# A change to a kernel

A Trainium2 kernel in Tile. Each change is traced through the code before it is run; then its result is given, and at the end why.

## The inputs

The reference program's inputs, by name, type and shape:

~~~text
x: float32 [4, 256, 64, 64]
L0_conv_w_qkv: float32 [512, 256]
L0_conv_bn1_gamma: float32 [512]
L0_conv_bn1_beta: float32 [512]
L0_conv_rel_emb: float32 [32, 127]
L0_conv_bn2_gamma: float32 [48]
L0_conv_bn2_beta: float32 [48]
L0_conv_bn3_gamma: float32 [512]
L0_conv_bn3_beta: float32 [512]
L1_conv_weight: float32 [256, 256, 3, 3]
L1_conv_alpha: float32 [1]
L1_conv_bias: float32 [256]
L2_conv_w1: float32 [128, 128, 3, 3]
L2_conv_w2: float32 [128, 128, 3, 3]
L2_conv_g1: float32 [128]
L2_conv_b1: float32 [128]
L2_conv_g2: float32 [256]
L2_conv_b2: float32 [256]
L2_conv_g3: float32 [128]
L2_conv_b3: float32 [128]
L3_conv_weight: float32 [64, 64, 3, 3]
L3_conv_alphas: float32 [1, 16]
L3_conv_betas: float32 [1, 16]
L3_conv_bias: float32 [256]
~~~

## The kernel

This version passes the check below. Parts that the changes do not touch are left out, as marked.

~~~python
from contextlib import ExitStack
import numpy as np
import concourse.bass as bass
import concourse.tile as tile
from concourse import mybir
from concourse._compat import with_exitstack
F32 = mybir.dt.float32
BF16 = mybir.dt.bfloat16
AF = mybir.ActivationFunctionType
ALU = mybir.AluOpType
AX = mybir.AxisListType
PSUM = bass.MemoryType.PSUM
DRAM = bass.MemoryType.DRAM
P = 128
B = 4
C = 256
HW = 4096
NB = 8
W = 64
G = 16
GP = 8
BN_EPS = 1e-5
GN_EPS = 1e-5
V_BN1G, V_BN1B, V_BN3G, V_BN3B = 0, 4, 8, 12
V_L1B, V_G1, V_B1, V_G2, V_B2, V_G3, V_B3, V_L3B, V_EVEN, V_N = 16, 18, 19, 20, 22, 24, 25, 26, 28, 29
M_ID, M_GRP, M_GRPS, M_ALL, M_TKC, M_KTC, M_SHUF, M_ODD, M_N = 0, 1, 2, 3, 4, 6, 8, 9, 10
GROUPS = [0, 1, 2, 3, 8, 9, 10, 11, 4, 5, 6, 7, 12, 13, 14, 15]
@with_exitstack
def network(ctx: ExitStack, tc, x, wqkv, relm, relt, relw, relv, counts, masks, vecs, rowv, ab, w1, l2w1, l2w2, l3w, mats, out):
    nc = tc.nc
    dram = ctx.enter_context(tc.tile_pool(name="dram", bufs=1, space=DRAM))
    const = ctx.enter_context(tc.tile_pool(name="const", bufs=1))
    keep = ctx.enter_context(tc.tile_pool(name="keep", bufs=1))
    def scratch(name, shape):
        return dram.tile(shape, F32, name=name, tag=name)
# ... lines 36 to 44 left out
    bk_d = [dram.tile([P, 2, 3, 4 * 3 * 64], BF16, name=f"bk_d{i}", tag=f"bk_d{i}") for i in range(2)]
    mt = const.tile([P, M_N, P], F32, name="mt")
    nc.sync.dma_start(out=mt, in_=mats)
    ident = mt[:, M_ID, :]
    vec = const.tile([P, V_N], F32, name="vec")
    nc.sync.dma_start(out=vec, in_=vecs)
    row = const.tile([P, 97], F32, name="row")
    nc.sync.dma_start(out=row, in_=rowv.partition_broadcast(P))
    msk = const.tile([P, G], F32, name="msk")
    nc.sync.dma_start(out=msk, in_=masks)
    abt = const.tile([P, 16], F32, name="abt")
    for h in range(2):
        nc.sync.dma_start(out=abt[64 * h : 64 * h + 64, :], in_=ab[h].partition_broadcast(64))
    def pool(stack, name, bufs=1, space=None, side=None):
        kw = {"space": space} if space is not None else {}
        return stack.enter_context(tc.tile_pool(name=name, bufs=bufs, side=side, reuse_waits="tile", **kw))
    uid = [0]
    def fresh(base):
        uid[0] += 1
        return f"{base}_{uid[0]}"
    def small(pool, shape, base="sm"):
        name = fresh(base)
        return pool.tile(shape, F32, name=name, tag=name)
    def inv_std(pool, var, eps, shape):
        t = small(pool, shape)
        nc.vector.tensor_scalar(t, var, eps, None, ALU.add)
        nc.scalar.activation(t, t, AF.Sqrt)
        r = small(pool, shape)
        nc.vector.reciprocal(r, t)
        return r
    def over_partitions(pool, psp, mean, var, own, spread, k):
        ps = psp.tile([P, 4, k], F32, name=fresh("pst"), tag="pst")
# ... lines 77 to 82 left out
        for m in spread:
            gm = small(pool, [P, k])
            gv = small(pool, [P, k])
            pm = psp.tile([P, 4, k], F32, name=fresh("pst"), tag="pst")
# ... lines 87 to 92 left out
    def bn_affine(pool, mean, var, gamma, beta, k):
        r = inv_std(pool, var, BN_EPS, [P, k])
        s = small(keep, [P, k])
        nc.vector.tensor_tensor(s, r, gamma, ALU.mult)
        c = small(keep, [P, k])
        nc.vector.tensor_tensor(c, mean, s, ALU.mult)
        nc.vector.tensor_tensor(c, beta, c, ALU.subtract)
        return s, c
    def load_shuffled(dst, src, t, step=P):
        for par in range(2):
            r = par * step + 64 * t
            nc.sync.dma_start(out=dst[par:P:2, :], in_=src[r : r + 64, :])
    def kernel_rows(u, w, a, c):
        v = nc.vector
        v.tensor_scalar(u[:, 0], w[:, 0], 0.25, None, ALU.mult)
        v.tensor_copy(u[:, 5], w[:, 2])
        v.tensor_tensor(a, w[:, 0], w[:, 2], ALU.add)
        v.tensor_tensor(u[:, 1], a, w[:, 1], ALU.add)
        v.tensor_tensor(u[:, 2], a, w[:, 1], ALU.subtract)
        v.tensor_scalar(u[:, 1:3], u[:, 1:3], -1.0 / 6, None, ALU.mult)
        v.scalar_tensor_tensor(c, w[:, 2], 4.0, w[:, 0], ALU.mult, ALU.add)
        v.scalar_tensor_tensor(u[:, 3], w[:, 1], 2.0, c, ALU.mult, ALU.add)
        v.scalar_tensor_tensor(u[:, 4], w[:, 1], -2.0, c, ALU.mult, ALU.add)
        v.tensor_scalar(u[:, 3:5], u[:, 3:5], 1.0 / 24, None, ALU.mult)
    bqh = ctx.enter_context(ExitStack())
    bqp = pool(bqh, "b_q", 5, side="right")
    with ExitStack() as ph:
# ... lines 120 to 127 left out
        psp = pool(ph, "a_ps", 2, PSUM)
        pst = pool(ph, "a_pst", 1, PSUM)
        wt = wp.tile([P, 2, 512], F32, name="wt")
        nc.sync.dma_start(out=wt, in_=wqkv.rearrange("(t p) o -> p t o", p=P))
        st1 = sp.tile([P, 2, B * NB, 6], F32, name="st1")
        mx = sp.tile([P, 2, B], F32, name="mx")
        def normalised(b):
# ... lines 135 to 137 left out
            for half in range(2):
                for t in range(2):
                    xt = xp_.tile([P, HW // 2], F32, name=f"xa_{b}_{t}_{half}", tag="xa")
# ... lines 141 to 152 left out
        psv = pst.tile([P, C], F32, name="psv", tag="psv")
        squares = []
        def add_squares():
            b, m, sq = squares.pop(0)
            for j in range(2):
                a = 2 * (m % 2) + j
                nc.tensor.matmul(
                    psv[32 * a : 32 * a + 32, :], lhsT=mt[:, M_ALL, 0:32], rhs=sq[:, j, :],
                    start=(b == 0 and m < 2), stop=(b == B - 1 and m >= 2 * NB - 2), tile_position=(0, 32 * a),
                )
        pieces = [(t, dx) for t in range(2) for dx in range(3)]
        sizes = sp.tile([P, len(pieces)], F32, name="sizes")
        delta = sp.tile([P, 2], F32, name="delta")
        def weights_1(i, name):
            w = kp.tile([P, 3, C], F32, name=f"{name}_{i}", tag="w")
            nc.sync.dma_start(out=w, in_=w1[i])
            return w
        def threshold():
            for i in range(len(pieces)):
                nc.vector.tensor_reduce(
                    sizes[:, i : i + 1], weights_1(i, "wa").rearrange("p a o -> p (a o)"), AX.X, ALU.add,
                    apply_absolute_value=True,
                )
            s = small(sp, [P, 1])
            nc.vector.tensor_reduce(s, sizes, AX.X, ALU.add)
            ps = pst.tile([P, 1], F32, name="pdelta", tag="pst")
            nc.tensor.matmul(ps, lhsT=mt[:, M_ALL, :], rhs=s, start=True, stop=True)
            nc.vector.tensor_scalar(delta[:, 0:1], ps, 1.0 / (2 * 9 * C), 0.7, ALU.mult, ALU.mult)
            nc.vector.tensor_scalar(delta[:, 1:2], delta[:, 0:1], -1.0, None, ALU.mult)
        def ternary(i):
            t, dx = pieces[i]
            w = weights_1(i, "wb")
            alpha = row[:, 96:97]
            up = kp.tile([P, 3, C], F32, name=f"up_{i}", tag="up")
            nc.vector.tensor_scalar(up, w, delta[:, 0:1], alpha, ALU.is_gt, ALU.mult)
            nc.vector.tensor_scalar(w, w, delta[:, 1:2], alpha, ALU.is_lt, ALU.mult)
            nc.vector.tensor_tensor(w, up, w, ALU.subtract)
            u = kp.tile([P, 6, C], F32, name=f"u1_{i}", tag="u")
            kernel_rows(u, w, up[:, 0], up[:, 1])
            nc.sync.dma_start(out=u1_d[:, t, dx], in_=u)
        ready = normalised(0)
        for b in range(B):
            xs, gm, rs = ready
            qs = [qp.tile([P, 8, 8, 64], F32, name=f"qs{t}_{b}", tag="qs") for t in range(2)]
            for k in range(NB):
                xg = gp_.tile([P, 2, 512], F32, name=f"xg_{b}_{k}", tag="xg")
# ... lines 199 to 203 left out
                for o in range(2):
                    ps = psp.tile([P, 8, 64], F32, name=f"po_{b}_{k}_{o}", tag="po", bufs=3)
# ... lines 206 to 215 left out
                if k % 2 == 0:
                    vs = vp.tile([P, C, 8], F32, name=f"vs_{b}_{k}", tag="vs")
                for half in range(2):
                    pv = psp.tile([P, 2, C], F32, name=f"pv_{b}_{k}_{half}", tag="pv")
# ... lines 220 to 228 left out
                    sq = jp.tile([P, 2, C], F32, name=f"vq_{b}_{k}_{half}", tag="vq")
# ... lines 230 to 258 left out
        pm = pst.tile([P, 4, 2], F32, name="pm", tag="pst")
# ... lines 260 to 278 left out
    def spread_scales(sp, psp, xs, order, tag="pst"):
        ps = psp.tile([P, 2, G], F32, name=fresh(tag), tag=tag)
# ... lines 281 to 294 left out
    with ExitStack() as ph:
# ... lines 296 to 304 left out
        rm = rp.tile([P, 120, 8], F32, name="rm")
        nc.sync.dma_start(out=rm, in_=relm)
        et = rp.tile([64, 8, P], F32, name="et")
        nc.sync.dma_start(out=et, in_=relt)
        tb = rp.tile([P, 8, P], F32, name="tb")
        rsum = rp.tile([P, 8], F32, name="rsum")
        for a in range(8):
            ps = psq.tile([P, P], F32, name=f"ptb_{a}", tag="pq")
            nc.tensor.matmul(ps, lhsT=et[:, a, :], rhs=et[:, a, :], start=True, stop=True)
            nc.vector.scalar_tensor_tensor(tb[:, a, :], ps, 8.0, mt[:, M_GRP, :], ALU.mult, ALU.mult)
            ps = psq.tile([P, 1], F32, name=f"prs_{a}", tag="pq")
# ... lines 316 to 324 left out
        acc = sp.tile([P, 2, GP, B * 8], F32, name="acc")
        esum = sp.tile([P, 2, G, B], F32, name="esum")
        def projections(j):
            b, s = divmod(j, 4)
            q = bqp.tile([P, 4, 8, 64], F32, name=f"qb_{j}", tag="qb")
# ... lines 330 to 340 left out
        def term_sums(j, q, step, prods):
            b, s = divmod(j, 4)
            gs = slice(4 * s, 4 * s + 4)
            if step == 0:
                m = jp.tile([P, 4, 8], F32, name=f"m_{j}", tag="m")
# ... lines 346 to 348 left out
                prods.append(jp.tile([P, 4, 8, 64], F32, name=f"pr_{j}", tag="pr", bufs=1))
            for a in (2 * step, 2 * step + 1):
                ps = psq.tile([P, 4, 64], F32, name=f"ptq_{j}_{a}", tag="pq")
# ... lines 352 to 357 left out
        def position_terms(q, ts, gp, nb, jh, name):
            pds = [psd.tile([P, 4, 32, 8], F32, name=f"pd_{name}_{t}_{jh}", tag="pd") for t in range(2)]
# ... lines 360 to 378 left out
        def product(ts, o, k, col, gp, name):
            ps = psq.tile([P, 8, 64], F32, name=f"pq_{name}_{k}", tag="pq")
# ... lines 381 to 394 left out
        wr = kp.tile([P, 9, 64], F32, name="wr")
        for h in range(2):
            nc.sync.dma_start(out=wr[64 * h : 64 * h + 64], in_=l3w)
        def weights_3(t, dx):
            src = wr.rearrange("p (a d) o -> p a d o", d=3)[:, :, dx, :]
            e = kp.tile([P, 4, 3, 64], F32, name=f"ew_{t}_{dx}", tag="ew")
            w = kp.tile([P, 3, C], F32, name=f"w3_{t}_{dx}", tag="w3")
# ... lines 402 to 409 left out
            u = kp.tile([P, 6, C], F32, name=f"u3_{t}_{dx}", tag="u3")
# ... lines 411 to 413 left out
        def weights_2(i, g):
            w = kp.tile([P, 9, 64], F32, name=f"w2_{i}_{g}", tag="w2")
# ... lines 416 to 421 left out
            u = kp.tile([P, 4, 3 * 64], F32, name=f"u2_{i}_{g}", tag="u2")
            t = kp.tile([P, 3 * 64], F32, name=f"t2_{i}_{g}", tag="t2")
# ... lines 424 to 430 left out
            parts = kp.tile([P, 3, 4 * 3 * 64], BF16, name=f"k2_{i}_{g}", tag="k2")
# ... lines 432 to 456 left out
        for b in range(B):
            for gp in range(GP):
# ... lines 459 to 462 left out
                o = op.tile([P, 32, 64, 2], F32, name=f"o_{b}_{gp}", tag="o")
                for nb in range(2):
                    ts = [tp_.tile([P, 16, 64, 2], F32, name=f"t{t}_{b}_{gp}_{nb}", tag=f"t{t}") for t in range(2)]
# ... lines 466 to 488 left out
        for h in range(2):
            rows = slice(64 * h, 64 * h + 64)
            ps = pss.tile([P, 2, GP], F32, name=f"pmq_{h}", tag="pmq")
# ... lines 492 to 495 left out
            ps = pss.tile([P, 2, G], F32, name=f"pme_{h}", tag="pme")
# ... lines 497 to 509 left out
        def term_scales(coef):
            xs = []
            m = small(sp, [P, 2, G])
            nc.vector.tensor_tensor(m, coef, msk.unsqueeze(1).to_broadcast([P, 2, G]), ALU.mult)
            own = small(sp, [P, 2])
            nc.vector.tensor_reduce(own, m, AX.X, ALU.add)
            for t in range(2):
                v = small(sp, [P, 2])
                nc.vector.tensor_tensor(v, xs1[t], own[:, t : t + 1].to_broadcast([P, 2]), ALU.mult)
                xs.append(v)
            return spread_scales(sp, pss, xs, M_KTC)
# ... lines 521 to 534 left out
    st3 = cp.tile([P, 2, 2, B * NB, 6], F32, name="st3")
# ... lines 536 to 544 left out
    vb = [rp.tile([P, 2, 4, 32, 8], F32, name=f"vb{m}") for m in range(4)]
# ... lines 546 to 548 left out
    pt = pp.tile([P, 32, 4 * 64 * 2 + 16], F32, name="pt")[:, :, 0 : 4 * 64 * 2].rearrange(
        "p i (a n b) -> p i a n b", a=4, b=2
    )
    rb = pp.tile([P, 32, 64, 2], F32, name="rb")
    rw = cp_.tile([P, 2, 127], F32, name="rw")
    nc.sync.dma_start(out=rw, in_=relw)
    ve = cp_.tile([P, W, 32], F32, name="ve")
# ... lines 556 to 559 left out
    cnt = cp_.tile([P, 2, 16, 32], F32, name="cnt")
# ... lines 561 to 563 left out
    def attention(general, good):
        scale_e = se if general else seq
        def load_values(u, m):
            b, th = units[u]
            for r in range(2):
                for h in range(2):
                    nc.scalar.dma_start(
                        out=vb[m][64 * r : 64 * r + 64, h, :, 16 * r : 16 * r + 16, :]
                        .rearrange("p a c m -> p a (c m)"),
                        in_=vt_d[b][m, r, 64 * h : 64 * h + 64, 4 * th : 4 * th + 4]
                        .rearrange("p a c m -> p a (c m)"),
                    )
        qts = {}
        def terms(u, m):
            b, th = units[u]
            q = qp.tile([P, 8, 2, 64], F32, name=f"qc_{b}_{th}_{m}_{general}", tag="qc")
# ... lines 580 to 590 left out
        def scores(u, k):
# ... lines 592 to 595 left out
            si = ip.tile([P, 4, 4, P], F32, name=f"si_{b}_{th}_{k}_{general}", tag="si")
# ... lines 597 to 600 left out
            es = [
                pse.tile([P, 2, 4, 64, 2], F32, name=f"e_{b}_{th}_{k}_{y}_{general}", tag="e") for y in range(2)
# ... lines 603 to 627 left out
        def shifted(u, k):
            for i in range(4 * k, 4 * k + 4):
                for a in range(4):
                    s = pt[:, i, a].rearrange("p n b -> p (n b)")
                    ps = pso.tile([P, P], F32, name=f"sh_{u}_{i}_{a}", tag="o")
                    nc.tensor.transpose(ps, s, ident)
                    m = wp.tile([P, 2], F32, name=f"mx_{u}_{i}_{a}", tag="mx")
                    nc.vector.tensor_reduce(m, ps.rearrange("p (r j) -> p r j", r=2), AX.X, ALU.max)
                    mb = wp.tile([P, 2, 64], F32, name=f"mb_{u}_{i}_{a}", tag="mb")
                    nc.vector.tensor_copy(mb, m.unsqueeze(2).to_broadcast([P, 2, 64]))
                    ps = pso.tile([P, P], F32, name=f"sm_{u}_{i}_{a}", tag="o")
                    nc.tensor.matmul(ps, lhsT=mb.rearrange("p r j -> p (r j)"), rhs=ident, start=True, stop=True)
                    nc.vector.tensor_tensor(s, s, ps, ALU.subtract)
        def exponentials(u, k):
            b, th = units[u]
            for a in range(4):
                gp = 4 * th + a
                s = pt[:, 4 * k : 4 * k + 4, a].rearrange("p i n b -> p i (n b)")
                if general:
                    nc.scalar.activation(s, s, AF.Exp)
                else:
                    nc.scalar.activation(s, s, AF.Exp, scale=s2q[:, gp : gp + 1])
        dens = {}
        def sums(u, k):
            h = k // 4
            if k % 4 == 0:
                dens[u, h] = psn.tile([P, P], F32, name=f"den_{u}_{h}_{general}", tag="den")
            for i in range(4 * (k % 4), 4 * (k % 4) + 4):
                for a in range(4):
                    nc.tensor.matmul(
                        dens[u, h][32 * a : 32 * a + 32], lhsT=ones[:, i, :],
                        rhs=pt[:, 16 * h + i, a].rearrange("p n b -> p (n b)"),
                        start=(i == 0), stop=(i == 15), tile_position=(0, 32 * a),
                    )
        def reciprocals(u, h):
            rd = wp.tile([P, P], F32, name=f"rd_{u}_{h}_{general}", tag="rd")
            nc.vector.reciprocal(rd, dens[u, h])
            if not general:
                for op_, lim in ((ALU.is_ge, 1e-20), (ALU.is_le, 1e20)):
                    w = wp.tile([P, P], F32, name=f"ok_{u}_{h}_{lim}", tag="ok")
                    nc.gpsimd.tensor_scalar(w, rd, lim, None, op_)
                    nc.gpsimd.tensor_tensor(good, good, w, ALU.mult)
            for y in range(2):
                ps = pse.tile([P, 8, P], F32, name=f"pr_{u}_{h}_{y}_{general}", tag="e")
                for i in range(8):
                    for a in range(4):
                        rows = slice(32 * a, 32 * a + 32)
                        nc.tensor.matmul(
                            ps[rows, i, :], lhsT=pick[rows, 8 * y + i, :], rhs=rd[rows, :],
                            start=True, stop=True, tile_position=(32 * a, 32 * a),
                        )
                c = 16 * h + 8 * y
                nc.scalar.copy(rb[:, c : c + 8].rearrange("p i n b -> p i (n b)"), ps)
        def values(u, k):
            ps = pso.tile([P, 8, 64], F32, name=f"pa_{u}_{k}_{general}", tag="o")
            for m in range(8):
                n = 8 * k + m
                for a in range(4):
                    nc.tensor.matmul(
                        ps[32 * a : 32 * a + 32, m, :], lhsT=vb[n // 16][:, n % 2, a, :, n // 2 % 8],
                        rhs=pt[:, :, a, n, :], start=True, stop=True, tile_position=(0, 32 * a),
                    )
            return ps
        def values_out(u, k, ps):
            b, th = units[u]
            o = wp.tile([P, 8, 32, 2], F32, name=f"o0_{u}_{k}_{general}", tag="o0")
            nc.vector.tensor_tensor(
                o, ps.rearrange("p n (a b) -> p n a b", b=2),
                rb[:, :, 8 * k : 8 * k + 8, :].rearrange("p a n b -> p n a b"), ALU.mult,
            )
            of = o.rearrange("p n a b -> p (n a b)")
            nc.vector.bn_stats(st3[:, th, 0, b * NB + k, :], of)
            nc.scalar.dma_start(out=at_d[0][b][bass.ts(th, P), bass.ts(k, 512)], in_=of)
        o1s = {}
        def embedded(u, k):
            ps = pso.tile([P, 4, 64, 2], F32, name=f"pe_{u}_{k}_{general}", tag="o")
            for m in range(8):
                i = 8 * k + m
                for a in range(4):
                    nc.tensor.matmul(
                        ps[32 * a : 32 * a + 32, m // 2, :, m % 2], lhsT=ve[:, 63 - i, :],
                        rhs=pt[:, i // 2, a, :, i % 2], start=True, stop=True, tile_position=(0, 32 * a),
                    )
            if k == 0:
                o1s[u] = op.tile([P, 64, 32, 2], F32, name=f"o1_{u}_{general}", tag="o1")
# ... lines 713 to 716 left out
        def embedded_out(u):
            b, th = units[u]
            of = o1s[u].rearrange("p n a b -> p (n a b)")
            for k in range(NB):
                nc.vector.bn_stats(st3[:, th, 1, b * NB + k, :], of[:, bass.ts(k, 512)])
            nc.scalar.dma_start(out=at_d[1][b][bass.ts(th, P), :], in_=of)
        def next_scores(u, k):
            scores(u, k)
            if general:
                shifted(u, k)
            exponentials(u, k)
            if k > 1:
                sums(u, k - 2)
            if k == 6:
                reciprocals(u, 0)
# ... lines 732 to 751 left out
        def last_unit():
            u = len(units) - 1
            for k in range(NB):
                embedded(u, k)
            embedded_out(u)
            for k in range(NB):
                values_out(u, k, values(u, k))
        return last_unit
    good = cp.tile([P, P], F32, name="good")
# ... lines 761 to 766 left out
    ps = pso.tile([P, 1], F32, name="pbad", tag="o")
    nc.tensor.matmul(ps[0:1], lhsT=bad, rhs=mt[:, M_ALL, 0:1], start=True, stop=True)
    count = cp.tile([1, 1], mybir.dt.int32, name="count")
    nc.vector.tensor_copy(count, ps[0:1])
    lost = nc.values_load(count[0:1, 0:1], min_val=0, max_val=P)
    with tc.If(lost > 0):
        attention(True, None)
    last_unit()
    def value_norm(th, two, psp):
        mv3 = small(keep, [P, 2])
        nc.vector.bn_aggr(mv3, st3[:, th, two].rearrange("p k s -> p (k s)"))
        var, gam = mv3[:, 1:2], vec[:, V_BN3G + 2 * th + two : V_BN3G + 2 * th + two + 1]
        if two == 0:
            sv = s1[:, 2 + th : 3 + th]
            nc.vector.tensor_tensor(var, var, sv, ALU.mult)
            nc.vector.tensor_tensor(var, var, sv, ALU.mult)
            g = small(keep, [P, 1])
            nc.vector.tensor_tensor(g, gam, sv, ALU.mult)
            gam = g
        prm = small(keep, [P, 2])
        r = inv_std(keep, var, BN_EPS, [P, 1])
        nc.vector.tensor_tensor(prm[:, 0:1], r, gam, ALU.mult)
        nc.vector.tensor_tensor(prm[:, 1:2], mv3[:, 0:1], prm[:, 0:1], ALU.mult)
        beta = vec[:, V_BN3B + 2 * th + two : V_BN3B + 2 * th + two + 1]
        nc.vector.tensor_tensor(prm[:, 1:2], beta, prm[:, 1:2], ALU.subtract)
        ps = psp.tile([P, 2], F32, name=f"pprm{th}{two}", tag="pst")
        nc.tensor.matmul(ps, lhsT=mt[:, M_SHUF, :], rhs=prm, start=True, stop=True)
        res = small(keep, [P, 2])
        nc.vector.tensor_copy(res, ps)
        return res
    cph.close()
    cih.close()
    def norm_stats(pool, psp, mv, ts, own, tag):
        ((gm, gv),) = over_partitions(pool, psp, mv[:, ts, 0], mv[:, ts, 1], own, [own], ts.stop - ts.start)
        return gm, inv_std(pool, gv, GN_EPS, [P, ts.stop - ts.start])
    def input_rows(v, pad):
# ... lines 803 to 816 left out
    def output_rows(psp, op, u, vs, co, xh, bias, name, order):
        ms = [None] * 6
        c, sm = [None, None], [None, None]
        def product(k, t, first, last):
            if first:
                ms[k] = psp.tile([P, 8, 64], F32, name=f"{name}_{k}", tag="conv")
            for dx in range(3):
                nc.tensor.matmul(
                    ms[k], lhsT=u[:, t, dx, k, bass.ts(co, P)], rhs=vs[t][:, k, :, dx : dx + 64],
                    start=(first and dx == 0), stop=(last and dx == 2),
                )
        if order:
            for k in range(6):
                product(k, order[0], True, False)
        for k in range(6):
            if order:
                product(k, order[1], False, True)
            else:
                product(k, 0, True, False)
                product(k, 1, False, True)
            if k in (2, 4):
                i = k // 2 - 1
                c[i] = op.tile([P, 8, 64], F32, name=f"{name}_c{i}", tag=f"c{i}", bufs=1)
                sm[i] = op.tile([P, 8, 64], F32, name=f"{name}_s{i}", tag=f"s{i}", bufs=1)
# ... lines 841 to 849 left out
        o = [op.tile([P, 8, 64], F32, name=f"{name}_o{r}", tag="o") for r in range(4)]
# ... lines 851 to 858 left out
    def half_stats(st, h, src):
        for k in range(NB // 2):
            nc.vector.bn_stats(st[:, 4 * h + k, :], src[:, bass.ts(k, 512)])
    X_PLACES = [(0, 1, 2, 3), (4, 5, 0, 2), (1, 3, 4, 0), (5, 2, 1, 4)]
    def conv_layer(name, ph, weights, x_order, tr_order, own, load, biases, first, finish):
# ... lines 864 to 869 left out
        sp = pool(ph, f"{name}_s")
        pst = pool(ph, f"{name}_pst", 1, PSUM)
        psp = pool(ph, f"{name}_ps", 7, PSUM)
        pads = [padp.tile([P, 34, 66], F32, name=f"{name}_pad{h}", tag=f"pad{h}") for h in range(2)]
        u = wp.tile([P, 2, 3, 6, C], F32, name=f"{name}_u", tag="u")
        def set_up():
            for h in range(2):
                nc.gpsimd.memset(pads[h][:, 33 * h, :], 0.0)
                nc.gpsimd.memset(pads[h][:, 1 - h : 34 - h, 0], 0.0)
                nc.gpsimd.memset(pads[h][:, 1 - h : 34 - h, 65], 0.0)
        def load_weights():
            for t in first:
                for dx in range(3):
                    nc.sync.dma_start(out=u[:, t, dx], in_=weights[:, t, dx])
        xs, vs, mvs, shifts = {}, {}, {}, {}
        def place(b, t):
            xs[b, t] = []
            for h in range(2):
                s = X_PLACES[b][2 * t + h]
                xs[b, t].append(xslots[s].tile([P, HW // 2], F32, name=f"{name}x_{b}_{t}_{h}", tag="x"))
            return xs[b, t]
        def prepare(b, t):
            if t == 0 or b not in mvs:
                mvs[b] = small(sp, [P, 2, 2])
            st = sp.tile([P, NB, 6], F32, name=f"{name}st_{b}_{t}", tag=f"st{t}")
            shifts[b, t] = load(b, t, place(b, t), ap_, st, sp, pst)
            nc.vector.bn_aggr(mvs[b][:, t, :], st.rearrange("p k s -> p (k s)"))
            if shifts[b, t] is not None:
                nc.vector.tensor_tensor(mvs[b][:, t, 0:1], mvs[b][:, t, 0:1], shifts[b, t], ALU.add)
        norms = {}
        def norm(b, ts):
            gm, rs = norm_stats(sp, pst, mvs[b], ts, own, name)
            for t in range(ts.start, ts.stop):
                i = t - ts.start
                nb = small(sp, [P, 1])
                if shifts[b, t] is None:
                    nc.vector.scalar_tensor_tensor(
                        nb, gm[:, i : i + 1], -1.0, rs[:, i : i + 1], ALU.mult, ALU.mult
                    )
                else:
                    nc.vector.tensor_tensor(nb, shifts[b, t], gm[:, i : i + 1], ALU.subtract)
                    nc.vector.tensor_tensor(nb, nb, rs[:, i : i + 1], ALU.mult)
                norms[b, t] = nb, rs[:, i : i + 1]
        def transform(b, t, h):
            nb, rs = norms[b, t]
            own_, other = xs[b, t][h], xs[b, t][1 - h]
            nc.scalar.activation(
                pads[h][:, 1:33, 1:65], own_.rearrange("p (h w) -> p h w", w=64), AF.Identity, bias=nb, scale=rs
            )
            row_, dst = (other[:, 0:64], 33) if h == 0 else (other[:, HW // 2 - 64 : HW // 2], 0)
            nc.scalar.activation(pads[h][:, dst, 1:65], row_, AF.Identity, bias=nb, scale=rs)
            s = 2 * ((2 * b + h) % 3) + t
            v = tslots[s].tile([P, 6, 8, 66], F32, name=f"{name}tr_{b}_{t}_{h}", tag="tr")
            input_rows(v, pads[h])
            vs[b, t, h] = v
        def chunk(b, h, co, order):
            bias = biases[:, co : co + 1]
            if shifts[b, co] is not None:
                bias = small(sp, [P, 1])
                nc.vector.tensor_tensor(bias, biases[:, co : co + 1], shifts[b, co], ALU.add)
            output_rows(
                psp, op, u, [vs[b, 0, h], vs[b, 1, h]], co, xs[b, co][h], bias, f"{name}c_{b}_{co}_{h}", order
            )
            finish(b, h, co, xs[b, co][h], sp, pst)
        def rest():
            for b in range(B):
                chunk(b, 0, 0, first if b == 0 else None)
                if b + 1 < B:
                    prepare(b + 1, 0)
                chunk(b, 0, 1, None)
                if b + 1 < B:
                    prepare(b + 1, 1)
                    norm(b + 1, slice(0, 2))
                chunk(b, 1, 0, None)
                if b + 1 < B:
                    for t in range(2):
                        transform(b + 1, t, 0)
                chunk(b, 1, 1, None)
                if b + 1 < B:
                    for t in range(2):
                        transform(b + 1, t, 1)
        return set_up, load_weights, prepare, norm, transform, rest, sp, pst
    mv2 = keep.tile([P, B, 2, 2], F32, name="mv2")
    gm2 = keep.tile([P, B, 2], F32, name="gm2")
    rs2 = keep.tile([P, B, 2], F32, name="rs2")
    with ExitStack() as ph:
        prs, shift = {}, {}
        def load_1(b, t, xh, ap_, st, sp, pst):
            for half in range(2):
                load_shuffled(xh[half], x[b][:, bass.ts(half, HW // 2)], t)
            for two in (1, 0):
                if b == 0:
                    prs[t, two] = value_norm(t, two, pst)
                for half in range(2):
                    for q in range(4):
                        part = bass.ts(4 * half + q, HW // 8)
                        cols = bass.ts(q, HW // 8)
                        a = ap_.tile([P, HW // 8], F32, name=f"a_{b}_{t}_{half}_{q}_{two}", tag=f"a{two}")
# ... lines 968 to 973 left out
            if b == 0:
                shift[t] = small(keep, [P, 1])
                nc.vector.tensor_tensor(shift[t], prs[t, 0][:, 1:2], prs[t, 1][:, 1:2], ALU.add)
            return shift[t]
        st_x2 = {}
        def finish_1(b, h, co, xh, sp, pst):
            if h == 0:
                st_x2[b, co] = sp.tile([P, NB, 6], F32, name=f"stx2_{b}_{co}", tag=f"sx{co}")
            half_stats(st_x2[b, co], h, xh)
            nc.sync.dma_start(out=x2_d[b][bass.ts(co, P), bass.ts(h, HW // 2)], in_=xh)
            if h == 1:
                nc.vector.bn_aggr(mv2[:, b, co, :], st_x2[b, co].rearrange("p k s -> p (k s)"))
                if co == 1:
                    gm, rs = norm_stats(sp, pst, mv2[:, b], slice(0, 2), M_GRPS, "2")
                    nc.vector.tensor_copy(gm2[:, b, :], gm)
                    nc.vector.tensor_copy(rs2[:, b, :], rs)
        set_up, load_weights, prepare, norm, transform, rest, sp, pst = conv_layer(
            "d", ph, u1_d, (0, 1, 3, 5, 2, 4), (2, 3, 0, 1, 4, 5), M_GRPS, load_1,
            vec[:, V_L1B : V_L1B + 2], (0, 1), finish_1,
        )
        set_up()
        with tc.high_priority():
            prepare(0, 0)
        load_weights()
        norm(0, slice(0, 1))
        transform(0, 0, 0)
        prepare(0, 1)
        norm(0, slice(1, 2))
        transform(0, 1, 0)
        for t in range(2):
            transform(0, t, 1)
        rest()
    def binary_rows(v, pad):
        d = [pad[:, r : r + 31 : 2, :] for r in range(4)]
        for k, (i, j, op) in enumerate(
            ((0, 2, ALU.subtract), (1, 2, ALU.add), (2, 1, ALU.subtract), (1, 3, ALU.subtract))
        ):
            nc.vector.tensor_tensor(v[:, k], d[i], d[j], op)
    def binary_conv(psp, lp, parts, vs, q, dst, st, name):
        ms = []
        for k in range(4):
            m = psp.tile([P, 8, 64], F32, name=f"{name}_{k}", tag="conv")
            for i in range(3):
                for dx in range(3):
                    for g in range(2):
                        nc.tensor.matmul(
                            m[64 * g : 64 * g + 64], lhsT=parts[:, g, i, k, dx, :],
                            rhs=vs[g][:, k, 8 * (q % 2) : 8 * (q % 2) + 8, dx : dx + 64],
# ... lines 1022 to 1024 left out
        o = lp.tile([P, 2, 8, 64], F32, name=f"{name}_o", tag="lk")
# ... lines 1026 to 1030 left out
        nc.vector.tensor_tensor(c, c, ms[3], ALU.subtract)
        rows = dst.rearrange("p (q r w) -> p r q w", r=2, w=64)
        for r in range(2):
            nc.vector.scalar_tensor_tensor(rows[:, r], o[:, r], 0.01, o[:, r], ALU.mult, ALU.max)
        of = o.rearrange("p r q w -> p (r q w)")
        nc.scalar.activation(of, dst, AF.Copy, accum_out=st[:, 0:1])
        nc.scalar.activation(of, dst, AF.Square, accum_out=st[:, 1:2])
    with ExitStack() as ph:
# ... lines 1039 to 1043 left out
        wp2 = pool(ph, "e_w2")
        tslots = {k: pool(ph, f"e_t{k}") for k in (0, 2, 3)}
        wp1 = pool(ph, "e_w1")
        tslots.update({k: pool(ph, f"e_t{k}") for k in (1, 4, 5)})
        padq = pool(ph, "e_q")
        jp = pool(ph, "e_j")
        psp = pool(ph, "e_ps", 8, PSUM)
        pads = [[(padp if t == h == 1 else padq).tile([P, 34, 66], BF16, name=f"e_pad{t}{h}", tag=f"pad{t}{h}")
                 for h in range(2)] for t in range(2)]
        for t in range(2):
            for h in range(2):
                nc.gpsimd.memset(pads[t][h][:, 33 * h, :], 0.0)
                nc.gpsimd.memset(pads[t][h][:, 1 - h : 34 - h, 0], 0.0)
                nc.gpsimd.memset(pads[t][h][:, 1 - h : 34 - h, 65], 0.0)
        parts = []
        for i, p_ in enumerate((wp1, wp2)):
            k = p_.tile([P, 2, 3, 4, 3, 64], BF16, name=f"e_k{i}", tag="k")
# ... lines 1061 to 1063 left out
        for b in (3, 0, 1, 2):
            y[b] = yp.tile([P, HW], F32, name=f"y{b}", tag=f"y{b}")
        ngm2 = small(keep, [P, B, 2])
        nmr2 = small(keep, [P, B, 2])
        st = [sp.tile([P, B, 4, 2], F32, name=f"st_y{i}") for i in range(2)]
        def sums_affine(st, gamma, beta):
            tot = small(sp, [P, 2])
            nc.vector.tensor_reduce(tot, st.rearrange("p b q k -> p k (b q)"), AX.X, ALU.add)
            mv = small(sp, [P, 2])
            nc.vector.tensor_scalar(mv, tot, 1.0 / (B * HW), None, ALU.mult)
            m2 = small(sp, [P, 1])
            nc.vector.tensor_tensor(m2, mv[:, 0:1], mv[:, 0:1], ALU.mult)
            nc.vector.tensor_tensor(mv[:, 1:2], mv[:, 1:2], m2, ALU.subtract)
            nc.vector.tensor_scalar(mv[:, 1:2], mv[:, 1:2], 0.0, None, ALU.max)
            return mv, *bn_affine(sp, mv[:, 0:1], mv[:, 1:2], gamma, beta, 1)
        cross = sp.tile([P, B, 4], F32, name="cross")
        def inside(t, h, rows=slice(0, P)):
            return pads[t][h][rows, 1 - h : 34 - h, 1:65]
        def transformed(b, t, h, i):
            s = 2 * ((2 * (B * i + b) + 1 + h) % 3) + t
            v = tslots[s].tile([P, 4, 16, 66], BF16, name=f"e_tr{i}_{b}_{t}_{h}", tag="tr")
            binary_rows(v, pads[t][h])
            return v
        def rows_of(b, t, h, name):
            xt = xp_.tile([P, 33, 64], F32, name=f"{name}_{b}_{t}_{h}", tag="x2")
            r = 31 * h
            nc.sync.dma_start(
                out=xt.rearrange("p h w -> p (h w)"), in_=x2_d[b][bass.ts(t, P), r * 64 : (r + 33) * 64]
            )
            return xt
        xa = {}
        def prepare_1(b, h):
            if h == 0:
                nc.vector.tensor_scalar(ngm2[:, b], gm2[:, b], -1.0, None, ALU.mult)
                nc.vector.tensor_tensor(nmr2[:, b], ngm2[:, b], rs2[:, b], ALU.mult)
            vs = []
            for t in range(2):
                xt = rows_of(b, t, h, "x2")
                nc.scalar.activation(inside(t, h), xt, AF.Sign, bias=ngm2[:, b, t : t + 1])
                vs.append(transformed(b, t, h, 0))
                if t == 0:
                    xa[b, h] = xt
            return vs
        def chunk_1(b, q, vs):
            dst = y[b][:, bass.ts(q, 1024)]
            binary_conv(psp, lp, parts[0], vs, q, dst, st[0][:, b, q], f"pc1_{b}_{q}")
            h = q // 2
            r = 16 * (q % 2) + h
            junk = jp.tile([P, 1024], F32, name=f"junk_{b}_{q}", tag="junk")
            nc.vector.tensor_tensor(
                junk, dst, xa[b, h][:, r : r + 16, :].rearrange("p h w -> p (h w)"), ALU.mult
            )
            nc.scalar.activation(junk, junk, AF.Copy, accum_out=cross[:, b, q : q + 1])
        def images(prepare, chunk, ready):
            for b in range(B):
                nxt = []
                for q in range(4):
                    chunk(b, q, ready[q // 2])
                    if q % 2 == 1 and b + 1 < B:
                        nxt.append(prepare(b + 1, q // 2))
                ready = nxt
        ready = [prepare_1(0, h) for h in range(2)]
        m = small(sp, [P, B, 2])
        mean = small(sp, [P, 2])
        var = small(sp, [P, 2])
        d = small(sp, [P, B, 2])
        nc.vector.tensor_tensor(m, mv2[:, :, :, 0], gm2, ALU.subtract)
        nc.vector.tensor_tensor(m, m, rs2, ALU.mult)
        nc.vector.tensor_reduce(mean, m.rearrange("p b t -> p t b"), AX.X, ALU.add)
        nc.vector.tensor_scalar(mean, mean, 1.0 / B, None, ALU.mult)
        nc.vector.tensor_tensor(m, m, mean.unsqueeze(1).to_broadcast([P, B, 2]), ALU.subtract)
        nc.vector.tensor_tensor(m, m, m, ALU.mult)
        nc.vector.tensor_tensor(d, mv2[:, :, :, 1], rs2, ALU.mult)
        nc.vector.tensor_tensor(d, d, rs2, ALU.mult)
        nc.vector.tensor_tensor(d, d, m, ALU.add)
        nc.vector.tensor_reduce(var, d.rearrange("p b t -> p t b"), AX.X, ALU.add)
        nc.vector.tensor_scalar(var, var, 1.0 / B, None, ALU.mult)
        sx = small(keep, [P, 2, B])
        cx = small(keep, [P, 2, B])
        def half_scales(t, shift):
            sz, cz = bn_affine(
                sp, mean[:, t : t + 1], var[:, t : t + 1], vec[:, V_G2 + t : V_G2 + t + 1],
                vec[:, V_B2 + t : V_B2 + t + 1], 1,
            )
            if shift is not None:
                nc.vector.scalar_tensor_tensor(cz, shift, sz, cz, ALU.mult, ALU.add)
            nc.vector.tensor_scalar(sx[:, t], rs2[:, :, t], sz, None, ALU.mult)
            nc.vector.tensor_scalar(cx[:, t], nmr2[:, :, t], sz, cz, ALU.mult, ALU.add)
            return sz
        images(prepare_1, chunk_1, ready)
        half_scales(1, None)
        mv, sy1, cy1 = sums_affine(st[0], vec[:, V_G1 : V_G1 + 1], vec[:, V_B1 : V_B1 + 1])
        my = small(sp, [P, B])
        nc.vector.tensor_reduce(my, st[0][:, :, :, 0], AX.X, ALU.add)
        e = small(sp, [P, B])
        nc.vector.tensor_reduce(e, cross, AX.X, ALU.add)
        nc.vector.scalar_tensor_tensor(e, e, 1.0 / HW, rs2[:, :, 0], ALU.mult, ALU.mult)
        w = small(sp, [P, B])
        nc.vector.scalar_tensor_tensor(w, my, 1.0 / HW, nmr2[:, :, 0], ALU.mult, ALU.mult)
        nc.vector.tensor_tensor(e, e, w, ALU.add)
        cov = small(sp, [P, 1])
# ... lines 1165 to 1171 left out
        nc.vector.tensor_scalar(var[:, 0:1], var[:, 0:1], 0.0, None, ALU.max)
        nc.vector.tensor_tensor(mean[:, 0:1], mean[:, 0:1], vec[:, V_B1 : V_B1 + 1], ALU.add)
        sa = small(sp, [P, 1])
        nc.vector.tensor_tensor(sa, sy1, half_scales(0, cy1), ALU.mult)
        def prepare_2(b, h):
            for t in (1, 0):
                xt = rows_of(b, t, h, "x3")
                if t == 0:
                    nc.scalar.activation(
                        xt, xt, AF.Identity, bias=cx[:, 0, b : b + 1], scale=sx[:, 0, b : b + 1]
                    )
                    xf = xt.rearrange("p h w -> p (h w)")
                    nc.vector.scalar_tensor_tensor(
                        xf, y[b][:, 64 * 31 * h : 64 * (31 * h + 33)], sa, xf, ALU.mult, ALU.add
                    )
                    nc.sync.dma_start(out=z_d[b][:, bass.ts(h, HW // 2)], in_=xf[:, 64 * h : 64 * h + HW // 2])
                for g in range(2):
                    src = xt[64 * g : 64 * g + 64]
                    kw = {} if t == 0 else {
                        "bias": cx[64 * g : 64 * g + 64, 1, b : b + 1], "scale": sx[64 * g : 64 * g + 64, 1, b : b + 1]
                    }
                    nc.scalar.activation(inside(g, h, slice(64 * t, 64 * t + 64)), src, AF.Sign, **kw)
            return [transformed(b, g, h, 1) for g in range(2)]
        def chunk_2(b, q, vs):
            binary_conv(
                psp, lp, parts[1], vs, q, y[b][:, bass.ts(q, 1024)], st[1][:, b, q], f"pc2_{b}_{q}"
            )
            if q % 2 == 1:
                cols = bass.ts(q // 2, HW // 2)
                nc.sync.dma_start(out=y_d[b][:, cols], in_=y[b][:, cols])
        images(prepare_2, chunk_2, [prepare_2(0, h) for h in range(2)])
        _, sy2, cy2 = sums_affine(st[1], vec[:, V_G3 : V_G3 + 1], vec[:, V_B3 : V_B3 + 1])
    with ExitStack() as ph:
        sg = keep.tile([P, 2, 2, B], F32, name="sg")
        shift_y = small(keep, [P, B])
        def load_3(b, t, xh, ap_, st, sp, pst):
            for half in range(2):
                xt = xh[half]
                nc.sync.dma_start(
                    out=xt, in_=x2_d[b].rearrange("(p two) f -> two p f", two=2)[t][:, bass.ts(half, HW // 2)]
                )
                for q in range(4):
                    part = bass.ts(4 * half + q, HW // 8)
                    cols = bass.ts(q, HW // 8)
                    a = ap_.tile([P, HW // 8], F32, name=f"x3_{b}_{t}_{half}_{q}", tag="a0")
                    nc.sync.dma_start(out=a[0:P:2, :], in_=z_d[b][64 * t : 64 * t + 64, part])
                    nc.sync.dma_start(out=a[1:P:2, :], in_=x2_d[b][P + 64 * t : P + 64 * t + 64, part])
                    nc.vector.scalar_tensor_tensor(
                        xt[:, cols], a, sg[:, t, 0, b : b + 1], xt[:, cols], ALU.mult, ALU.add
                    )
                    if t == 0:
                        yq = ap_.tile([P, HW // 8], F32, name=f"yq_{b}_{half}_{q}", tag="a1")
                        nc.sync.dma_start(out=yq, in_=y_d[b][:, part])
                        nc.vector.scalar_tensor_tensor(xt[:, cols], yq, sy2, xt[:, cols], ALU.mult, ALU.add)
                half_stats(st, half, xt)
            if t == 1:
                return sg[:, 1, 1, b : b + 1]
            nc.vector.tensor_tensor(shift_y[:, b : b + 1], sg[:, 0, 1, b : b + 1], cy2, ALU.add)
            return shift_y[:, b : b + 1]
        def finish_3(b, h, co, xh, sp, pst):
            nc.sync.dma_start(out=out[b, bass.ts(co, P), bass.ts(h, HW // 2)], in_=xh)
        set_up, load_weights, prepare, norm, transform, rest, sp, pst = conv_layer(
            "g", ph, u3_d, (0, 1, 2, 3, 4, 5), (0, 1, 2, 4, 3, 5), M_GRP, load_3,
            vec[:, V_L3B : V_L3B + 2], (1, 0), finish_3,
        )
        set_up()
        load_weights()
        for t in range(2):
            ps = pst.tile([P, 2, B], F32, name=f"psg{t}", tag="pst")
            rows = slice(64 * t, 64 * t + 64)
            for i, v in enumerate((sx, cx)):
                nc.tensor.matmul(ps[:, i], lhsT=mt[rows, M_ODD, :], rhs=v[rows, 1], start=True, stop=True)
            nc.vector.tensor_scalar(sg[:, t, 0], ps[:, 0], vec[:, V_EVEN : V_EVEN + 1], None, ALU.add)
            nc.vector.tensor_copy(sg[:, t, 1], ps[:, 1])
        for t in (1, 0):
            prepare(0, t)
            norm(0, slice(t, t + 1))
            for h in range(2):
                transform(0, t, h)
        rest()
def _matrices():
    p = np.arange(P)
    m = np.zeros((P, M_N, P), np.float32)
    m[:, M_ID] = np.eye(P)
    m[:, M_GRP] = (p[:, None] // 8 == p[None, :] // 8) / 8
    m[:, M_GRPS] = ((p[:, None] % 2 == p[None, :] % 2) & (p[:, None] // 16 == p[None, :] // 16)) / 8
    m[:, M_ALL] = 1 / P
    m[:, M_SHUF] = p[None, :] == 2 * (p[:, None] % 64) + p[:, None] // 64
    m[:, M_ODD] = p[None, :] == 2 * (p[:, None] % 64) + 1
    for t in range(2):
        same = p[:, None] % 8 == p[None, :] % 8
        m[:, M_TKC + t] = same & (p[None, :] // 64 == t)
        m[:, M_KTC + t] = same & (p[None, :] // 8 % 2 == t)
    return m
def _counts():
    ones = np.zeros((2, 64, 16, 16, 2), np.float32)
    pick = np.zeros((4, 16, 2, 16, 2, 16), np.float32)
    for r in range(2):
        for s in range(16):
            ones[r, :, s, s, r] = 1
            pick[:, s, r, s, r, :] = 1
    return np.stack([ones.reshape(P, 16, 32), pick.reshape(P, 16, 32)], axis=1)
def _embeddings(rel):
    m = np.zeros((2, 8, 8, 120, 8), np.float32)
    w = np.zeros((8, 2, 8, 2, 127), np.float32)
    for k in range(8):
        m[:, k, :, :, k] = rel[:, :, k : k + 120][:, :, ::-1]
        w[k, :, :, k % 2, :] = rel[:, :, ::-1]
    at = np.arange(64)[None, :] - np.arange(64)[:, None] + 63
    t = rel[:, :, at].transpose(2, 3, 0, 1).reshape(64, 8, 8, 2, 8).transpose(0, 1, 3, 2, 4)
    return {"relm": m.reshape(P, 120, 8), "relt": t.reshape(64, 8, P), "relw": w.reshape(P, 2, 127)}
def _layout(i):
    i = {k: np.asarray(v) for k, v in i.items()}
    def qkv_order(a):
        a = a.reshape(G, 32, -1)[GROUPS]
        return np.concatenate(
            [a[:, :8].reshape(P, -1), a[:, 8:16].reshape(P, -1), a[:, 16:].reshape(C, -1)]
        )
    def columns(a, k):
        return a.reshape(k, P).T
    def shuffled(a):
        return a.reshape(2, P).T.reshape(2, P).T
# ... lines 1294 to 1327 left out
def kernel(**inputs):
# ... lines 1329 to 1332 left out
    args = [
        nc.dram_tensor(f"in_{k}", a.shape, mybir.dt.from_np(a.dtype), kind="ExternalInput").ap()
        for k, a in arrays.items()
    ]
    args.append(nc.dram_tensor("out", (B, C, HW), F32, kind="ExternalOutput").ap())
# ... lines 1338 to 1342 left out
~~~

## The check

Each version is built for the chip and then run in the instruction-level simulator with its race detector on. The run must end, and the outputs must be finite and agree with the reference within bounds. A version can fail by a data race, a semaphore race, a deadlock, NaN or inf, wrong values, a read of memory that it has not written, or a refusal by the build. The simulator fills memory that was never written with NaN and refuses most reads of bytes that still belong to an earlier tile. Tile gives a tile its slot at its first write; tiles of one tag take their slots in the order in which the code first writes them, while other ready work may be reordered; a deadlock over slots is found when the kernel is built.

## Change 1, to the kernel above

~~~diff
--- before.py
+++ after.py
@@ -1047,7 +1047,8 @@
         tslots.update({k: pool(ph, f"e_t{k}") for k in (1, 4, 5)})
         padq = pool(ph, "e_q")
         jp = pool(ph, "e_j")
-        psp = pool(ph, "e_ps", 8, PSUM)
+        psb = pool(ph, "e_pst", 1, PSUM)
+        psp = pool(ph, "e_ps", 7, PSUM)
         pads = [[(padp if t == h == 1 else padq).tile([P, 34, 66], BF16, name=f"e_pad{t}{h}", tag=f"pad{t}{h}")
                  for h in range(2)] for t in range(2)]
         for t in range(2):
@@ -1150,8 +1151,16 @@
             nc.vector.tensor_scalar(sx[:, t], rs2[:, :, t], sz, None, ALU.mult)
             nc.vector.tensor_scalar(cx[:, t], nmr2[:, :, t], sz, cz, ALU.mult, ALU.add)
             return sz
+        half_scales(1, None)
         images(prepare_1, chunk_1, ready)
-        half_scales(1, None)
+        sg = keep.tile([P, 2, 2, B], F32, name="sg")
+        for t in range(2):
+            ps = psb.tile([P, 2, B], F32, name=f"psg{t}", tag="pst")
+            rows = slice(64 * t, 64 * t + 64)
+            for i, v in enumerate((sx, cx)):
+                nc.tensor.matmul(ps[:, i], lhsT=mt[rows, M_ODD, :], rhs=v[rows, 1], start=True, stop=True)
+            nc.vector.tensor_scalar(sg[:, t, 0], ps[:, 0], vec[:, V_EVEN : V_EVEN + 1], None, ALU.add)
+            nc.vector.tensor_copy(sg[:, t, 1], ps[:, 1])
         mv, sy1, cy1 = sums_affine(st[0], vec[:, V_G1 : V_G1 + 1], vec[:, V_B1 : V_B1 + 1])
         my = small(sp, [P, B])
         nc.vector.tensor_reduce(my, st[0][:, :, :, 0], AX.X, ALU.add)
@@ -1202,7 +1211,6 @@
         images(prepare_2, chunk_2, [prepare_2(0, h) for h in range(2)])
         _, sy2, cy2 = sums_affine(st[1], vec[:, V_G3 : V_G3 + 1], vec[:, V_B3 : V_B3 + 1])
     with ExitStack() as ph:
-        sg = keep.tile([P, 2, 2, B], F32, name="sg")
         shift_y = small(keep, [P, B])
         def load_3(b, t, xh, ap_, st, sp, pst):
             for half in range(2):
@@ -1236,18 +1244,12 @@
         )
         set_up()
         load_weights()
-        for t in range(2):
-            ps = pst.tile([P, 2, B], F32, name=f"psg{t}", tag="pst")
-            rows = slice(64 * t, 64 * t + 64)
-            for i, v in enumerate((sx, cx)):
-                nc.tensor.matmul(ps[:, i], lhsT=mt[rows, M_ODD, :], rhs=v[rows, 1], start=True, stop=True)
-            nc.vector.tensor_scalar(sg[:, t, 0], ps[:, 0], vec[:, V_EVEN : V_EVEN + 1], None, ALU.add)
-            nc.vector.tensor_copy(sg[:, t, 1], ps[:, 1])
         for t in (1, 0):
             prepare(0, t)
             norm(0, slice(t, t + 1))
-            for h in range(2):
-                transform(0, t, h)
+            transform(0, t, 0)
+        for t in (1, 0):
+            transform(0, t, 1)
         rest()
 def _matrices():
     p = np.arange(P)
~~~

### Trace

1. The diff, hunk by hunk.
 - Phase e PSUM: `psp` with 8 buffers becomes `psb` (1) plus `psp` (7).
 - `half_scales(1, None)` moves from after `images(prepare_1, chunk_1, ready)` to before it. It writes `sx[:, 1]` and `cx[:, 1]`, and reads `mean`, `var`, `vec`, `rs2`, `nmr2`.
 - `sg` and its two `psg` rounds move from phase g to just after those images, now with tag `pst` in `psb`.
 - The old `sg` tile and the old `psg` loop are removed.
 - The first transforms of phase g become (t=1,h=0), (t=0,h=0), (t=1,h=1), (t=0,h=1).

2. PSUM space. A `conv` tile `[P, 8, 64]` F32 is 8*64*4 = 2048 bytes, one bank. Seven give 7 banks. `psg` is 2*4*4 = 32 bytes, padded to one bank. The total is 8 of 8, so it fits.

3. Can seven `conv` buffers starve `binary_conv`? Each call allocates k = 0..3, four tiles. The first call takes slots 0-3, the second 4, 5, 6 and one that the first call has given back, the third four that are free again. A slot comes back once the first call's tile in it has been read. The combining lines are partly left out, but they belong to the earlier call, whose last printed read is `c, c, ms[3]`; four live tiles do not exceed seven. No cycle is visible.

4. The moved matmuls. `lhsT=mt[rows, M_ODD, :]` has 64 partitions by 128, and `rhs=v[rows, 1]` has 64 by 4, both starting at partition 0 or 64. The output is 128 by 4, F32, in PSUM. For i=0 the start clears the bank's bits and columns 0-3 are written. For i=1 the bits are cleared again and columns 4-7 are written. The Trainium skill's PSUM page says first_mm clears bits and not data, so `ps[:, 0]` survives; nothing accumulates. With one buffer, t=1 follows the vector reads of t=0. Operands are legal.

5. Who writes the inputs of the early `half_scales(1, None)`? `mean` and `var` are reduced over b before the call, and `mv2`, `gm2`, `rs2` are filled for b = 0..3 in phase d by `finish_1` at h=1, co=1. `sx[:, 1]` reads `rs2[:, :, 1]`, so all four columns are ready. Later changes to `mean[:, 0:1]` and `var[:, 0:1]` touch column 0 only.

6. The other input: is `nmr2` complete? The line is `nc.vector.tensor_scalar(cx[:, t], nmr2[:, :, t], sz, cz, ALU.mult, ALU.add)`, which reads b = 0..3. The only writer is in `prepare_1` under `if h == 0`: `nc.vector.tensor_tensor(nmr2[:, b], ngm2[:, b], rs2[:, b], ALU.mult)`.
 - Before the call, `ready = [prepare_1(0, h) for h in range(2)]` writes `nmr2[:, 0]` alone.
 - Inside `images`, b=0, q=1 calls `prepare_1(1, 0)`; b=1, q=1 calls `prepare_1(2, 0)`; b=2, q=1 calls `prepare_1(3, 0)`. At b=3 there is none.
 - The old call therefore saw four columns, while the new one sees one.

7. Can scheduling repair that? The read is traced before the writes of columns 1, 2 and 3, so the dependence is write-after-read: the writes are held behind the read. `nmr2` is `small(keep, [P, B, 2])` with its own name and tag, so its slot has had no earlier tile in it. Elements at b = 1..3, t = 1 are never written at the read, on every schedule.

8. Consequence. Were the read let through, `cx[:, 1, 1:4]` would take the NaN fill. It would enter `psg` through `v[rows, 1]`, then `sg[:, t, 1]`, and also the `bias` of the Sign in `prepare_2` for t=1. Nothing rewrites `cx[:, 1]`. The b=0 column would go through the matmul on its own free column and stay finite.

9. `sg` is now first written in phase e, in `keep`, and read by `load_3`; `keep` stays open to the end. Its lifetime is sound.

10. Transform order. For b=0, slots are s = 2*h + t: 2*0+1 = 1, 0, 3, 2, four distinct `tslots`. `pads[0]` is rewritten by t=0 after `input_rows` of t=1 has read it, and `pads[1]` likewise. `xs[0, 1]` sits in places 2 and 3 and `xs[0, 0]` in 0 and 1, so `prepare(0, 0)` overwrites nothing that the later transforms of t=1 need. This reordering closes clean.

11. Weighing. The PSUM split, the moved matmuls and the transform order hold. The early read of `nmr2[:, 1:4, 1]` is certain and comes before any consumer. Its primary form is a read of memory never written, met at that vector instruction; NaN in `cx` would be the same fault one step later, were that read let through, so a report by value would name NaN. The forecast is failure by the unwritten read.

Verdict before the run: it reads memory that it has not written, or goes out of bounds (chance of passing: 3 in 100).

### Result

The version read memory that it had not written, or went out of bounds.

~~~text
RuntimeError: Attempt to read data for sbuf tensor sm_201_41999 (id: 3367) accessed memory that's partially uninitialized
~~~

## Trying a fix

Step 6 found this fault. The message's partially uninitialized SBUF tensor is likely `nmr2`, a `small` tile as the prefix `sm_` shows; the call number 201 cannot be recounted across left-out lines. The repair must supply columns b = 1..3 before the early `half_scales(1, None)`.

~~~diff
--- before.py
+++ after.py
@@ -1095,7 +1095,4 @@
         xa = {}
         def prepare_1(b, h):
-            if h == 0:
-                nc.vector.tensor_scalar(ngm2[:, b], gm2[:, b], -1.0, None, ALU.mult)
-                nc.vector.tensor_tensor(nmr2[:, b], ngm2[:, b], rs2[:, b], ALU.mult)
             vs = []
             for t in range(2):
@@ -1124,4 +1121,6 @@
                         nxt.append(prepare(b + 1, q // 2))
                 ready = nxt
+        nc.vector.tensor_scalar(ngm2, gm2, -1.0, None, ALU.mult)
+        nc.vector.tensor_tensor(nmr2, ngm2, rs2, ALU.mult)
         ready = [prepare_1(0, h) for h in range(2)]
         m = small(sp, [P, B, 2])
~~~

`gm2` and `rs2` hold all four images when phase d ends, so two whole-tile instructions fill `ngm2` and `nmr2` before every reader, with the same values as before. No tile or space is added. What remains is what the first fault hid: seven `conv` buffers against four per call, the early `psg` rounds and the new transform order. The printed lines show no fault there; left-out combining lines and phase-g pool placement keep some doubt. Chance of passing: 88 in 100.

The patched version passed the check.

The pass confirms that filling `ngm2` and `nmr2` whole ahead of `ready` removes the unwritten read, and that the bank split, the moved `psg` rounds and the new transform order, run together, also pass the check; it proves none of them alone, and the patched version was not run on a chip. The patch cures the fault and gives up only the per-image placing of two small vector instructions. Filling `nmr2` whole just above the early `half_scales(1, None)` would serve it too, but `ngm2[:, 0]` must still be written before `ready`, because `prepare_1(0, h)` reads it as the `Sign` bias.

## Why change 1 failed

The rule that decides the case, that a version can fail by a read of memory that it has not written, comes from the check. In the passing kernel the call stood after `images`, whose trips b = 0, 1, 2 call `prepare_1` for images 1, 2, 3; that order protected it.

By the code a chip would be harmed too (not run): `cx[:, 1, 1:4]` is never recomputed, so leftover bytes would set the `Sign` bias in `prepare_2` and the shift in `sg`.

The trace in hindsight. The forecast before the first run was right. Step 6 decided it, by listing the writer of `nmr2` and counting the images written before the moved call. Step 7 rightly ruled out rescue by reordering. Recounted, the eight banks in step 2 and transform slots 1, 0, 3, 2 in step 10 hold. Step 3 leaned on combining lines left out of `binary_conv`, and step 10 on the unprinted body of `input_rows`. The patched version keeps the bank split, the moved `psg` matmuls and the transform order and passes, which settles those doubts for the check.

To carry over. When a call is moved earlier, list for each array that it reads which elements are written before the new place. Count the writes made by helpers inside any loop that the call has been moved ahead of, such as one image column per trip here, as not yet made.
